# A change to a kernel

A Trainium2 kernel in Tile. Each change is traced through the code before it is run; then its result is given, and at the end why.

## The inputs

From the reference program:

~~~python
kernel_name = 'mk_decoder_preln_d2_seqx_r4_3a4373'
~~~

The reference program's inputs, by name, type and shape:

~~~text
x: float32 [16, 112, 256]
ctx_1024: float32 [16, 375, 256]
L0_attn_Wq: float32 [256, 256]
L0_attn_bq: float32 [256]
L0_attn_Wk: float32 [256, 256]
L0_attn_bk: float32 [256]
L0_attn_Wv: float32 [256, 256]
L0_attn_bv: float32 [256]
L0_attn_Wo: float32 [256, 256]
L0_attn_bo: float32 [256]
L0_xattn_W_Q: float32 [256, 256]
L0_xattn_b_Q: float32 [256]
L0_xattn_W_K: float32 [256, 256]
L0_xattn_b_K: float32 [256]
L0_xattn_W_V: float32 [256, 256]
L0_xattn_b_V: float32 [256]
L0_xattn_W_O: float32 [256, 256]
L0_xattn_b_O: float32 [256]
L0_ffn_gate_w: float32 [256, 16]
L0_ffn_gate_b: float32 [16]
L0_ffn_shared_wg: float32 [256, 128]
L0_ffn_shared_wu: float32 [256, 128]
L0_ffn_shared_wd: float32 [128, 256]
L0_ffn_experts_wg: float32 [16, 256, 128]
L0_ffn_experts_wu: float32 [16, 256, 128]
L0_ffn_experts_wd: float32 [16, 128, 256]
L1_attn_W_qkv: float32 [256, 3072]
L1_attn_W_out: float32 [1024, 256]
L1_xattn_g1: float32 [256]
L1_xattn_b1: float32 [256]
L1_xattn_g2: float32 [256]
L1_xattn_b2: float32 [256]
L1_xattn_Wq: float32 [256, 512]
L1_xattn_Wkv: float32 [256, 1024]
L1_xattn_Wout: float32 [512, 256]
L1_xattn_bout: float32 [256]
L1_ffn_router_w: float32 [256, 8]
L1_ffn_router_b: float32 [8]
L1_ffn_w_c_fc: float32 [8, 256, 1024]
L1_ffn_b_c_fc: float32 [8, 1, 1024]
L1_ffn_w_gate: float32 [8, 256, 1024]
L1_ffn_b_gate: float32 [8, 1, 1024]
L1_ffn_w_c_proj: float32 [8, 1024, 256]
L1_ffn_b_c_proj: float32 [8, 1, 256]
~~~

## The kernel

This version passes the check below. Parts that the changes do not touch are left out, as marked.

~~~python
from contextlib import ExitStack
import numpy as np
import concourse.bass as bass
import concourse.tile as tile
from concourse import mybir
from concourse._compat import with_exitstack
F32 = mybir.dt.float32
U32 = mybir.dt.uint32
AF = mybir.ActivationFunctionType
ALU = mybir.AluOpType
AX = mybir.AxisListType
PSUM = bass.MemoryType.PSUM
DRAM = bass.MemoryType.DRAM
B, L, D = 16, 112, 256
S = 375
KC = 125
NKC = S // KC
# ... lines 18 to 25 left out
EPS_Z = 1e-6
BIG = 1e30
def _constants():
    p = np.arange(128)
    idx = (np.float32(np.pi / 2) * np.arange(1, L + 1, dtype=np.float32) / np.float32(L)).astype(np.float32)
# ... lines 31 to 37 stand in the diff
    )
    rows = lambda r: np.broadcast_to(np.asarray(r, np.float32)[None, :], (128, len(r)))
# ... lines 40 to 47 stand in the diff
        "rev8": rows(E1 - np.arange(E1)),
# ... lines 49 to 55 stand in the diff
                ((p[:, None] + 128 * i) % E0 == np.arange(B * E0)[None, :] % E0)
                & ((p[:, None] + 128 * i) // E0 < np.arange(B * E0)[None, :] // E0)
                for i in range(2)
            ],
            axis=1,
        ),
        "same": p[:, None] % E0 == np.arange(E0)[None, :],
        "full": rows(BLK * np.arange(NT // BLK)),
        "lower": rows((np.arange(E0)[None, :] < np.arange(E0)[:, None]).ravel()),
        "io_blk": rows(np.arange(NB0)),
        "row_id": 2 * p[:, None] + np.concatenate([2 * L * np.arange(B) + k for k in range(2)])[None, :],
# ... lines 67 to 69 left out
    for name, a in parts.items():
        at[name] = (o, a.shape[1])
        out.append(np.asarray(a, np.float32))
        o += a.shape[1]
    return np.ascontiguousarray(np.concatenate(out, axis=1)), at
CONSTS, CONST_AT = _constants()
@with_exitstack
def tile_decoder(ctx: ExitStack, tc: tile.TileContext, t: dict, out: bass.AP):
    nc = tc.nc
    def pool(stack, name, bufs, **kw):
        return stack.enter_context(tc.tile_pool(name=name, bufs=bufs, **kw))
    cp = pool(ctx, "const", 1)
# ... lines 82 to 106 stand in the diff
            mm(o, l, r, start=(i == 0), stop=(i == len(terms) - 1))
    def bcast(ap, n):
        return ap.unsqueeze(len(ap.shape)).to_broadcast(list(ap.shape) + [n])
    def over(ap, n):
# ... lines 111 to 121 stand in the diff
    ident = const("ident")
    ones = const("ones")
    eps = cp.tile([128, 1], F32, tag="eps", name="eps")
    nc.gpsimd.memset(eps, EPS_LN)
    power = cp.tile([128, NKC], F32, tag="power", name="power")
    nc.gpsimd.memset(power, -0.5)
    def rows_of(w):
        return w.rearrange("(c p) n -> p c n", p=128)
    WR = 6144
    w_all = wp.tile([128, 3 * WR], F32, tag="w", name="w_all")
    def load_w(at, parts):
        views, o = [], at
        for w in parts:
            c, k = w.shape[0] // 128, w.shape[1]
            v = w_all[:, o : o + c * k].rearrange("p (c n) -> p c n", c=c)
            nc.sync.dma_start(v, rows_of(w))
# ... lines 138 to 177 stand in the diff
    cr = cp.tile([KC, B * NKC], F32, tag="cr", name="cr")
    cstack = ExitStack()
    cxp = pool(cstack, "cx", 2)
    def load_ctx(b):
        cx = cxp.tile([KC, NKC, D], F32, tag="cx", name="cx")
# ... lines 183 to 233 stand in the diff
    def norm_one(lp, b, keep=None, affine=None, dst=None):
        if keep is None:
            mv = sm.tile([L, 2], F32, tag="nmv", name="nmv", bufs=4)
            r = sm.tile([L, 1], F32, tag="nr", name="nr", bufs=4)
        else:
            mv, r = keep[0][:, b, :], keep[1][:, b : b + 1]
        xn = lp.tile([L, D], F32, tag="xn", name="xn", bufs=2) if dst is None else dst
        stats_of(mv, x[:, b, :])
        rstd_pow(r, mv[:, 1:2])
        normed(xn, x[:, b, :], mv[:, 0:1], r)
        if affine is not None:
            mv2 = sm.tile([L, 2], F32, tag="nmv", name="nmv", bufs=4)
            r2 = sm.tile([L, 1], F32, tag="nr", name="nr", bufs=4)
            stats_of(mv2, xn)
# ... lines 248 to 254 stand in the diff
                nc.vector.tensor_copy(
                    xnT[:, :, b * L : (b + 1) * L], pt[:, : 2 * L].rearrange("p (c l) -> p c l", l=L)
                )
            else:
                for c in range(2):
                    nc.scalar.activation(
                        xnT[:, c, b * L : (b + 1) * L],
                        pt[:, c * L : (c + 1) * L],
                        AF.Identity,
                        bias=vec(affine[1] + c),
                        scale=vec(affine[0] + c),
                    )
        return to_xnT
    def xT(c, b, n=1):
        return xnT[:, c, b * L : (b + n) * L]
    def top_two(lp, v, n, rev):
        nb = v.shape[1]
# ... lines 272 to 275 left out
        for k in range(2):
            m, at, oh = b1(f"m{k}"), b1(f"at{k}"), bn(f"oh{k}")
            eq = bn("eq")
            nc.vector.tensor_reduce(m, cur, AX.X, ALU.max)
# ... lines 280 to 284 left out
            if k == 0:
                cur = bn("rest")
                nc.vector.scalar_tensor_tensor(
# ... lines 288 to 291 left out
                    ALU.mult,
                    ALU.add,
# ... lines 294 to 297 left out
    for c in range(2):
        for i, n in enumerate(("wg", "wu")):
# ... lines 300 to 304 left out
    nc.sync.dma_start(e3[:, :, 512:], t["L0_ffn_experts_wd"].rearrange("e p n -> p e n"))
    w_sh = w_all[:, 2 * WR + 4096 : 2 * WR + 4864]
    for i, n in enumerate(("wg", "wu")):
        nc.sync.dma_start(
# ... lines 309 to 315 stand in the diff
    xrow = f0.tile([L, B, RW], F32, tag="xrow", name="xrow")
    lg = f0.tile([L, B, E0], F32, tag="lg", name="lg")
    fill = f0.tile([128, RW], F32, tag="fill", name="fill")
# ... lines 319 to 322 left out
    nc.gpsimd.tensor_copy(fill[:, D : D + 1], const("none_id"))
# ... lines 324 to 326 left out
    def swiglu(sp, pg, pu, n):
        sg = sp.tile([128, n], F32, tag=f"sg{n}", name="sg", bufs=3)
        nc.scalar.activation(sg, pg, AF.Silu)
        nc.vector.tensor_tensor(sg, sg, pu, ALU.mult)
        return sg
    cxs = {b: load_ctx(b) for b in range(2)}
    with ExitStack() as ph:
        lp = pool(ph, "a0", 2)
        l1 = pool(ph, "a0one", 1)
        wq, wk, wv, wo = w_attn0
        attnT = l1.tile([128, 2, L, B], F32, tag="attnT", name="attnT")
# ... lines 338 to 461 stand in the diff
        one16 = const("one16")
        for i in range(2):
            nc.gpsimd.memset(qz[i], 0.0)
            nc.gpsimd.memset(mx[i], 0.0)
            nc.gpsimd.memset(va[i], 0.0)
            nc.gpsimd.memset(va[i][:, :, :, 16:17], 1.0)
            nc.vector.memset(kz[i], 0.0)
            nc.vector.tensor_scalar(
                kz[i].rearrange("p q s -> p (q s)"), kz[i].rearrange("p q s -> p (q s)"), one16, None, ALU.add
            )
        def spread(dst, src):
            for g in range(NQ):
                for i in range(4):
                    p = 64 * (g % 2) + 16 * i
                    nc.sync.dma_start(dst[32 * i : 32 * i + 16, g, :], src[p : p + 16, g // 2, :])
        cTs = {}
        def prep(b, part):
            if part == 0:
                if b + 2 < B:
                    cxs[b + 2] = load_ctx(b + 2)
                cT = lp.tile([128, 2, S], F32, tag="cT", name="cT", bufs=1)
                for c in range(2):
                    pt = bank()
# ... lines 485 to 494 left out
                pq = bank()
# ... lines 496 to 505 left out
            if part == 1:
                cT = cTs[b]
                kn = lp.tile([128, 2, S], F32, tag="kn", name="kn", bufs=1)
                for hf in range(2):
                    pk = bank()
# ... lines 511 to 513 left out
            if part == 2:
                cT = cTs.pop(b)
                for j in range(NKC):
                    pv = bank()
# ... lines 518 to 528 left out
        def scores(b, g):
            ps = [bank() for _ in range(4)]
# ... lines 531 to 560 left out
        def values(b, g, pr):
            po = bank()
# ... lines 563 to 574 left out
        def divide(b):
            oq = oqs.pop(b)
            pt = bank()
# ... lines 578 to 587 left out
        def out_T(b):
            o = os_.pop(b)
            oT = lp.tile([128, 2, L], F32, tag="oT", name="oT")
            pt = bank()
# ... lines 592 to 595 left out
        def out_proj(b, oT):
            po = bank()
# ... lines 598 to 602 left out
        def logits(b):
            pl = bank()
# ... lines 605 to 614 left out
        def shared_down(g, act):
            for j in range(2):
                po = bank()
# ... lines 618 to 623 left out
        with tc.manual_schedule(engines={mybir.EngineType.PE}):
# ... lines 625 to 632 left out
            for n, (b, g) in enumerate(quads):
# ... lines 634 to 639 left out
                if b:
# ... lines 641 to 648 left out
                    if g == 3:
                        out_proj(b - 1, oT.pop(b - 1))
# ... lines 651 to 654 left out
                if behind is not None:
# ... lines 656 to 659 left out
            late.pop(0)()
# ... lines 661 to 669 left out
            late.pop(0)()
            logits(B - 1)
            a3 = shared_up(3)
            shared_down(3, a3)
    w_qkv = load_w(2 * WR, [t["L1_attn_W_qkv"][i] for i in range(3)])
# ... lines 675 to 681 stand in the diff
            nc.scalar.activation(lgf, lgf, AF.Exp, scale=-1.0)
            nc.vector.tensor_scalar(lgf, lgf, 1.0, None, ALU.add)
            nc.vector.reciprocal(lgf, lgf)
            (oh0, v0), (oh1, v1) = top_two(l1, lg, E0, const("rev16", L))
            flat = lambda a: a.rearrange("p b n -> p (b n)")
            both = one([L, B * E0], "both")
            nc.vector.tensor_add(both, flat(oh0), flat(oh1))
            pc = bank()
            for i in range(2):
                mm(pc[:, i * L : (i + 1) * L], both[:, i * 128 : (i + 1) * 128], ones[:L, :L], start=True, stop=True)
            cnt = one([128, 2, L], "cnt")
            nc.vector.tensor_copy(cnt.rearrange("p i l -> p (i l)"), pc[:, : 2 * L])
            pr = bank()
            later = const("later").rearrange("p (i n) -> p i n", i=2)
            mm_sum(
                pr[:L, : B * E0],
                [(const("before", L), both)] + [(cnt[:, i, :], later[:, i, :]) for i in range(2)],
            )
            pn = bank()
            mm_sum(pn[:L, :E0], [(cnt[:, i, :], const("same")) for i in range(2)])
            nt = one([L, E0, NT // BLK], "nt")
            nc.vector.tensor_tensor(
                nt, over(const("full", L), E0), bcast(pn[:L, :E0], NT // BLK), ALU.is_lt
            )
            nb, sb, end = one([L, E0], "nb"), one([L, E0], "sb"), one([L, E0], "end")
# ... lines 707 to 723 left out
            tot = one([L, B], "tot")
# ... lines 725 to 765 left out
            def turn(j):
                pt = bank()
                for c in range(2):
                    nc.tensor.transpose(pt[:, c * BLK : (c + 1) * BLK], xbs[j][:, c * 128 : (c + 1) * 128], ident)
                xTs[j] = lp.tile([128, 2 * BLK], F32, tag="bxT", name="bxT", bufs=3)
                nc.vector.tensor_copy(xTs[j], pt[:, : 2 * BLK])
# ... lines 772 to 780 left out
            def turn_act(j):
                pt = bank()
# ... lines 783 to 785 left out
            def down(j):
                xb = xbs.pop(j)
                po = bank()
# ... lines 789 to 791 left out
                to = lp.tile([BLK, 1], U32, tag="to", name="to", bufs=4)
# ... lines 793 to 798 left out
            for n in range(NB0 + 3):
                if n < NB0:
                    fetch(n + 5)
                    turn(n)
# ... lines 803 to 808 left out
    f0s.close()
    ffn1_units = [(hb, e) for hb in range(2) for e in range(E1)]
    def load_ffn1(n):
        if n < len(ffn1_units):
            e = ffn1_units[n][1]
            w_ffn1[n] = load_w(
                (n + 1) % 2 * WR, [t["L1_ffn_w_c_fc"][e], t["L1_ffn_w_gate"][e], t["L1_ffn_w_c_proj"][e]]
# ... lines 816 to 819 left out
    lg1 = cp.tile([L, B, E1], F32, tag="lg1", name="lg1")
    prob = [cp.tile([L, B], F32, tag=f"prob{k}", name=f"prob{k}") for k in range(2)]
    row = [cp.tile([L, B], U32, tag=f"row{k}", name=f"row{k}") for k in range(2)]
# ... lines 823 to 829 stand in the diff
        bs = slice(4 * q, 4 * q + 4)
        (oh0, v0), (oh1, v1) = top_two(lp, lg1[:, bs, :], E1, const("rev8", L))
        p0, ex = prob[0][:, bs], prob[1][:, bs]
        nc.vector.tensor_sub(ex, v1, v0)
        nc.scalar.activation(ex, ex, AF.Exp)
        nc.vector.tensor_scalar(p0, ex, 1.0, None, ALU.add)
        nc.vector.reciprocal(p0, p0)
# ... lines 837 to 843 stand in the diff
            b1 = lambda name: lp.tile([L, 4], F32, tag=f"rt_{name}", name=name, bufs=1)
            tmp = lp.tile([L, 4, E1], F32, tag="rt_tmp", name="tmp", bufs=1)
            for k in range(2):
                pos, ei, ok, rf = b1(f"pos{k}"), b1(f"ei{k}"), b1(f"ok{k}"), b1(f"rf{k}")
                o3 = (oh0, oh1)[k]
                nc.vector.tensor_tensor(
                    tmp, o3, pc[:L, 4 * k * E1 : 4 * (k + 1) * E1].rearrange("p (b n) -> p b n", n=E1), ALU.mult
                )
                nc.vector.tensor_reduce(pos, tmp, AX.X, ALU.add)
                nc.vector.tensor_tensor(tmp, o3, over(const("io8", L), 4), ALU.mult)
                nc.vector.tensor_reduce(ei, tmp, AX.X, ALU.add)
                nc.vector.tensor_scalar(ok, pos, CAP - 0.5, None, ALU.is_lt)
                nc.vector.tensor_scalar(pos, pos, float(CAP - 1), None, ALU.min)
                nc.vector.scalar_tensor_tensor(rf, ei, float(HS), pos, ALU.mult, ALU.add)
                nc.vector.tensor_tensor(row[k][:, bs], rf, const("base", L)[:, bs], ALU.add)
                nc.vector.scalar_tensor_tensor(pos, ei, float(CAP), pos, ALU.mult, ALU.add)
                nc.vector.scalar_tensor_tensor(pos, pos, 1.0, ok, ALU.add, ALU.mult)
                nc.vector.tensor_scalar(place[k][:, bs], pos, -1.0, None, ALU.add)
        return places
    def dispatch1(lp, b):
        slots = const("slots", L)
        dm = lp.tile([L, E1 * CAP], F32, tag="dm", name="dm", bufs=2)
        d1 = lp.tile([L, E1 * CAP], F32, tag="d1", name="d1", bufs=1)
        nc.vector.tensor_scalar(d1, slots, place[0][:, b : b + 1], None, ALU.is_equal)
        nc.vector.scalar_tensor_tensor(dm, slots, place[1][:, b : b + 1], d1, ALU.is_equal, ALU.add)
# ... lines 869 to 875 stand in the diff
            if c:
                nc.scalar.copy(dst, src)
            else:
                nc.vector.tensor_copy(dst, src)
# ... lines 880 to 886 stand in the diff
        late = []
        def evac(n, dst, src):
            if n % 2:
                nc.scalar.copy(dst, src)
            else:
                nc.vector.tensor_copy(dst, src)
        def project(oT, w, n_c, b, **ln):
            po = bank()
            mm_sum(po[:L, :D], [(oT[:, c, :], w[:, c, :]) for c in range(n_c)])
            nc.vector.tensor_add(x[:, b, :], x[:, b, :], po[:L, :D])
            late.append(norm_one(lp, b, **ln))
        qk1, v1 = {}, {}
        def pieces1(g):
            p, u = g // 2, g % 2
            def qk_piece(i, m0):
                if (i, m0) == (0, 0):
                    qk1[g] = lp.tile([128, 2, 4, 2 * L], F32, tag="qk", name="qk")
                w = w_q if i == 0 else w_k
                pq = bank()
                for m in range(2):
                    c0 = (4 * u + m0 + m) * 128
                    mm_sum(
                        pq[:, m * 2 * L : (m + 1) * 2 * L],
                        [(w[:, c, c0 : c0 + 128], xT(c, 2 * p, 2)) for c in range(2)],
                    )
                src = pq[:, : 4 * L].rearrange("p (m l) -> p m l", m=2)
                dst = qk1[g][:, i, m0 : m0 + 2, :]
# ... lines 914 to 917 left out
            def v_piece(i):
                if i == 0:
                    v1[g] = lp.tile([L, 2, 512], F32, tag="v", name="v")
                pv = bank()
# ... lines 922 to 926 left out
        def scores1(g, i):
            ps = [bank() for _ in range(2)]
# ... lines 929 to 946 left out
        def turned1(pr):
            pT = lp.tile([L, 2, 4, L], F32, tag="pT", name="pT")
            for k in range(2):
                pt = bank()
# ... lines 951 to 955 left out
        def values1(g, i, pT):
# ... lines 957 to 959 left out
            po = bank()
# ... lines 961 to 977 left out
        def c_piece(b, c):
# ... lines 979 to 984 left out
            pt = bank()
# ... lines 986 to 990 left out
        def k_piece(b, m):
            if m == 0:
                kTs[b] = lp.tile([128, 4, S], F32, tag="qk", name="kt")
            pk = bank()
            mm_sum(pk[:, :S], [(wkv[:, c, m * 128 : (m + 1) * 128], cTs[b][:, c, :]) for c in range(2)])
            nc.scalar.copy(kTs[b][:, m, :], pk[:, :S])
        def v_piece(b, j):
            if j == 0:
                vs[b] = lp.tile([KC, NKC, 512], F32, tag="v", name="vt")
            pv = bank()
            mm_sum(pv[:KC, :], [(cTs[b][:, c, j * KC : (j + 1) * KC], wkv[:, c, 512:]) for c in range(2)])
            nc.vector.tensor_copy(vs[b][:, j, :], pv[:KC, :])
        def q_piece(g, m):
            if m == 0:
                qTs[g] = lp.tile([128, 4, 4 * L], F32, tag="qt", name="qt")
            pq = bank()
            mm_sum(pq[:, : 4 * L], [(wq[:, c, m * 128 : (m + 1) * 128], xT(c, 4 * g, 4)) for c in range(2)])
            nc.scalar.mul(qTs[g][:, m, :], pq[:, : 4 * L], 0.125)
        def scores(b, u):
            ps = [bank() for _ in range(4)]
# ... lines 1011 to 1023 left out
            for i in range(4):
                nc.vector.tensor_reduce(top[:, i : i + 1], ps[i][:L, :S], AX.X, ALU.max, negate=True)
                nc.scalar.activation(
# ... lines 1027 to 1029 left out
                    bias=top[:, i : i + 1],
                    scale=1.0,
# ... lines 1032 to 1038 left out
        def turned(pr):
            pT = lp.tile([KC, 12, L], F32, tag="pT", name="pT")
            for q in range(3):
                pt = bank()
# ... lines 1043 to 1050 left out
        def values(b, u, pT):
            if u == 0:
                oT2[b] = lp.tile([128, 4, L], F32, tag="oT", name="oT", bufs=2)
            po = bank()
# ... lines 1055 to 1088 left out
        with tc.manual_schedule(engines={mybir.EngineType.PE}):
# ... lines 1090 to 1092 left out
            with tc.issue_after(got):
                w_o, wkv, wq, wo = load_w(
# ... lines 1095 to 1104 left out
            for n, (g, i) in enumerate(units):
                nxt = scores1(*units[n + 1]) if n + 1 < len(units) else None
                pT = turned1(pr)
# ... lines 1108 to 1136 left out
            for n, (b, u) in enumerate(units):
                pT = turned(pr)
# ... lines 1139 to 1151 left out
                if u == 0 and b:
                    project(oT2.pop(b - 1), wo, 4, b - 1, keep=(mv1, r1))
# ... lines 1154 to 1169 left out
                values(b, u, pT)
        project(oT2.pop(B - 1), wo, 4, B - 1, keep=(mv1, r1))
        load_ffn1(1)
        flush(0)
        after.append(lambda: routed(B - 1))
        while after:
            after.pop(0)()
# ... lines 1177 to 1183 stand in the diff
        NJ = HF // 128
        SC = 88
        def hidden(n, j, hT):
            hb, e = ffn1_units[n]
            wf, wg, _ = w_ffn1[n]
            ps = [bank() for _ in range(2)]
            for p, w in zip(ps, (wf, wg)):
                mm_sum(
# ... lines 1192 to 1198 left out
            nc.scalar.activation(gt, ps[1][:, :HS], AF.Identity, bias=vec(n_v + e * NJ + j), scale=1.0)
            nc.vector.scalar_tensor_tensor(
                hT[:, j, :], ps[0][:, :HS], vec(12 + e * NJ + j), gt, ALU.add, ALU.mult
# ... lines 1202 to 1205 left out
        def outputs(n, hT):
            e = ffn1_units[n][1]
            wo = w_ffn1[n][2]
            oT = lp.tile([128, 2, HS], F32, tag="oT", name="oT")
            for m in range(2):
                po = bank()
# ... lines 1212 to 1214 left out
        def rows_out(n, oT):
            hb, e = ffn1_units[n]
            os_ = lp.tile([SC, 3, D], F32, tag="os", name="os")
            for c0, nc_ in ((0, 2), (2, 1)):
                pt = bank()
# ... lines 1220 to 1230 left out
        def collect(b):
            for k in range(2):
                got = lp.tile([L, D], F32, tag="got", name="got", bufs=4)
                nc.gpsimd.indirect_dma_start(
# ... lines 1235 to 1237 left out
                    in_offset=bass.IndirectOffsetOnAxis(ap=row[k][:, b : b + 1], axis=0),
                )
                nc.vector.scalar_tensor_tensor(
                    x[:, b, :], got, prob[k][:, b : b + 1], x[:, b, :], ALU.mult, ALU.add
# ... lines 1242 to 1244 left out
        for n in range(len(ffn1_units) + 1):
            last = n == len(ffn1_units)
            hT = None if last else lp.tile([128, NJ, HS], F32, tag="hT", name="hT")
            for j in range(1 if last else NJ):
                if not last:
                    hidden(n, j, hT)
                if j == 0 and behind is not None:
# ... lines 1252 to 1257 left out
                if j == 2 and behind is not None:
                    rows_out(behind[0], oT)
                    if n == E1:
                        for b in range(HB):
                            collect(b)
# ... lines 1263 to 1269 stand in the diff
    from concourse.bass_utils import run_bass_kernel_spmd as _run
    laid = {k: np.asarray(v) for k, v in inputs.items()}
    laid["L1_attn_W_qkv"] = laid["L1_attn_W_qkv"].reshape(D, 1024, 3).transpose(2, 0, 1)
    laid["consts"] = CONSTS
    nc = _bacc.Bacc("TRN2", target_bir_lowering=False, num_devices=1)
    arrays, args = {}, {}
    for name, a in laid.items():
        a = np.ascontiguousarray(a)
        arrays[f"in_{name}_dram"] = a
        args[name] = nc.dram_tensor(f"in_{name}_dram", a.shape, mybir.dt.from_np(a.dtype), kind="ExternalInput").ap()
    outs = [
        nc.dram_tensor(f"out_{i}_dram", shape, mybir.dt.from_np(np.dtype(dtype)), kind="ExternalOutput").ap()
        for i, (shape, dtype) in enumerate(_OUTS)
    ]
    with tile.TileContext(nc) as tc:
        tile_decoder(tc, args, *outs)
    r = _run(nc, [arrays], core_ids=[0])
    return r.results[0]["out_0_dram"]
~~~

## The check

Each version is built for the chip and then run in the instruction-level simulator with its race detector on. The run must end, and the outputs must be finite and agree with the reference within bounds. A version can fail by a data race, a semaphore race, a deadlock, NaN or inf, wrong values, a read of memory that it has not written, or a refusal by the build. The simulator fills memory that was never written with NaN and refuses most reads of bytes that still belong to an earlier tile. Tile gives a tile its slot at its first write; tiles of one tag take their slots in the order in which the code first writes them, while other ready work may be reordered; a deadlock over slots is found when the kernel is built. The race detector takes semaphore waits and drains, with what follows from them, as order. Queue order serves between TensorE's matmuls and transposes, except in the row-tile case below; on another engine it does not order a compute instruction's write after an earlier compute instruction's read, whatever the distance. It also counts as data races, when nothing orders them, two engines on one PSUM bank and 32-partition quadrant, reads included; two matmuls from different row tiles of one tiling mode into one bank and quadrant; and two Pool instructions in which different Q7 cores both read or both write the same 16 partitions, the cores being counted from each operand's start partition. A wait on an engine's compute instruction covers its earlier compute instructions. Most reads of SBUF or PSUM bytes last written under another tensor's name are refused, padding included.

## Change 1, to the kernel above

~~~diff
--- before.py
+++ after.py
@@ -31,7 +31,11 @@
     sin, cos = np.sin(idx), np.cos(idx)
     tok = np.zeros((128, 2), np.float32)
     tok[:L, 0], tok[:L, 1] = sin, cos
-    even = (p // 16) % 2 == 0
+    both = 14.0 * (tok[:L].astype(np.float64) @ tok[:L].astype(np.float64).T)
+    comp = np.zeros((128, L))
+    comp[:L] = both
+    total = np.zeros((128, 1))
+    total[:L, 0] = both.sum(axis=0)
     half = np.arange(8)
     block = np.concatenate(
         [p[:, None] // 16 == np.arange(128)[None, :] // 16, p[:, None] // 16 == half[None, :]], axis=1
@@ -40,8 +44,9 @@
     parts = {
         "ident": np.eye(128),
         "tok": tok,
-        "parity": np.stack([even * 0.25, ~even * 0.25], axis=1),
         "block": block,
+        "comp": comp,
+        "total": total,
         "before": p[:, None] < np.arange(L)[None, :],
         "ones": np.ones((128, 128)),
         "rev16": rows(E0 - np.arange(E0)),
@@ -49,7 +54,6 @@
         "io8": rows(np.arange(E1)),
         "slots": rows(np.arange(E1 * CAP)),
         "base": rows(CAP * (np.arange(B) % HB)),
-        "sincos": rows(np.concatenate([sin, cos])),
         "one16": (p[:, None] % 32 == 16),
         "later": np.concatenate(
             [
@@ -82,25 +86,10 @@
     xp = pool(ctx, "x", 1)
     sm = pool(ctx, "small", 3)
     wp = pool(ctx, "w", 1)
-    ps = {}
-    def psum_pools(singles=False):
-        stack = ExitStack()
-        kw = dict(space=PSUM, reuse_waits="tile")
-        if singles:
-            ps["T"] = ps["M"] = pool(stack, "psB", 8, **kw), "B"
-        else:
-            ps["S"] = pool(stack, "psS", 2, **kw), "S"
-            ps["T"] = pool(stack, "psT", 2, **kw), "T"
-            ps["M"] = pool(stack, "psM", 2, **kw), "M"
-        return stack
-    banks = psum_pools()
+    banks = pool(ctx, "ps", 8, space=PSUM, reuse_waits="tile")
     dr = pool(ctx, "dram", 1, space=DRAM)
-    def pair():
-        return ps["S"][0].tile([128, 2, 512], F32, tag=ps["S"][1], name="pS")
-    def bankT():
-        return ps["T"][0].tile([128, 512], F32, tag=ps["T"][1], name="pT")
-    def bankM():
-        return ps["M"][0].tile([128, 512], F32, tag=ps["M"][1], name="pM")
+    def bank():
+        return banks.tile([128, 512], F32, tag="B", name="pT")
     mm = nc.tensor.matmul
     def mm_sum(o, terms):
         for i, (l, r) in enumerate(terms):
@@ -111,11 +100,12 @@
         return ap.unsqueeze(1).to_broadcast([ap.shape[0], n, ap.shape[1]])
     x = xp.tile([L, B, D], F32, tag="x", name="x_res")
     xnT = xp.tile([128, 2, NT], F32, tag="xnT", name="xnT")
-    for g in range(4):
-        nc.sync.dma_start(x[:, 4 * g : 4 * g + 4, :], t["x"][4 * g : 4 * g + 4].rearrange("b l d -> l b d"))
     call = cp.tile([128, CONSTS.shape[1]], F32, tag="call", name="call")
-    first = CONST_AT["later"][0]
-    nc.scalar.dma_start(call[:, :first], t["consts"][:, :first])
+    early = CONST_AT["before"][0]
+    nc.scalar.dma_start(call[:, :early], t["consts"][:, :early])
+    def load_x(b, n):
+        nc.sync.dma_start(x[:, b : b + n, :], t["x"][b : b + n].rearrange("b l d -> l b d"))
+    load_x(0, 2)
     def const(name, p=128):
         o, n = CONST_AT[name]
         return call[:p, o : o + n]
@@ -138,40 +128,44 @@
             views.append(v)
             o += c * k
         return views
-    w_attn0 = load_w(2 * WR, [t["L0_attn_Wq"], t["L0_attn_Wk"], t["L0_attn_Wv"], t["L0_attn_Wo"]])
+    w_attn0 = load_w(2 * WR, [t[f"L0_attn_W{n}"] for n in "qkv"])
+    load_x(2, 2)
+    for g in range(1, 4):
+        load_x(4 * g, 4)
+    w_attn0 += load_w(2 * WR + 1536, [t["L0_attn_Wo"]])
     bV = cp.tile([KC, D], F32, tag="bV", name="bV")
-    nc.gpsimd.dma_start(bV, t["L0_xattn_b_V"].partition_broadcast(KC))
+    nc.sync.dma_start(bV, t["L0_xattn_b_V"].partition_broadcast(KC))
     gate_b = cp.tile([L, E0], F32, tag="gate_b", name="gate_b")
-    nc.gpsimd.dma_start(gate_b, t["L0_ffn_gate_b"].partition_broadcast(L))
+    nc.sync.dma_start(gate_b, t["L0_ffn_gate_b"].partition_broadcast(L))
     router_b = cp.tile([L, E1], F32, tag="router_b", name="router_b")
-    nc.gpsimd.dma_start(router_b, t["L1_ffn_router_b"].partition_broadcast(L))
+    nc.sync.dma_start(router_b, t["L1_ffn_router_b"].partition_broadcast(L))
     gate_w = cp.tile([128, 2, E0], F32, tag="gate_w", name="gate_w")
-    nc.gpsimd.dma_start(gate_w, rows_of(t["L0_ffn_gate_w"]))
+    nc.sync.dma_start(gate_w, rows_of(t["L0_ffn_gate_w"]))
     router_w = cp.tile([128, 2, E1], F32, tag="router_w", name="router_w")
-    nc.gpsimd.dma_start(router_w, rows_of(t["L1_ffn_router_w"]))
+    nc.sync.dma_start(router_w, rows_of(t["L1_ffn_router_w"]))
     bo2 = cp.tile([L, 2, D], F32, tag="bo2", name="bo2")
     for i, n in enumerate(("L0_attn_bo", "L0_xattn_b_O")):
-        nc.gpsimd.dma_start(bo2[:, i, :], t[n].partition_broadcast(L))
+        nc.sync.dma_start(bo2[:, i, :], t[n].partition_broadcast(L))
     n_h = E1 * HF // 128
     v_o = 12 + n_h
     n_v = v_o + 2 * E1
-    vs_ = ExitStack()
-    vp = pool(vs_, "vrows", 1)
-    vrow = vp.tile([n_v, 128], F32, tag="vrow", name="vrow")
-    for i, n in enumerate(
-        ("L0_xattn_b_Q", "L0_xattn_b_K", "L1_xattn_g1", "L1_xattn_b1", "L1_xattn_g2", "L1_xattn_b2")
-    ):
-        nc.gpsimd.dma_start(vrow[2 * i : 2 * i + 2, :], t[n].rearrange("(r c) -> r c", c=128))
-    nc.gpsimd.dma_start(vrow[v_o:, :], t["L1_ffn_b_c_proj"].rearrange("e o (r c) -> (e o r) c", c=128))
-    nc.gpsimd.dma_start(vrow[12:v_o, :], t["L1_ffn_b_c_fc"].rearrange("e o (r c) -> (e o r) c", c=128))
-    grow = vp.tile([n_h, 128], F32, tag="grow", name="grow")
-    nc.gpsimd.dma_start(grow, t["L1_ffn_b_gate"].rearrange("e o (r c) -> (e o r) c", c=128))
     vT = cp.tile([128, n_v + n_h], F32, tag="vT", name="vT")
-    pv = bankT()
-    nc.tensor.transpose(pv[:, :n_v], vrow, ident[:n_v, :n_v])
-    nc.tensor.transpose(pv[:, n_v : n_v + n_h], grow, ident[:n_h, :n_h])
-    nc.vector.tensor_copy(vT, pv[:, : n_v + n_h])
-    vs_.close()
+    def load_vectors(vp):
+        vrow = vp.tile([n_v, 128], F32, tag="vrow", name="vrow")
+        for i, n in enumerate(
+            ("L0_xattn_b_Q", "L0_xattn_b_K", "L1_xattn_g1", "L1_xattn_b1", "L1_xattn_g2", "L1_xattn_b2")
+        ):
+            nc.sync.dma_start(vrow[2 * i : 2 * i + 2, :], t[n].rearrange("(r c) -> r c", c=128))
+        nc.sync.dma_start(vrow[v_o:, :], t["L1_ffn_b_c_proj"].rearrange("e o (r c) -> (e o r) c", c=128))
+        nc.sync.dma_start(vrow[12:v_o, :], t["L1_ffn_b_c_fc"].rearrange("e o (r c) -> (e o r) c", c=128))
+        grow = vp.tile([n_h, 128], F32, tag="grow", name="grow")
+        nc.sync.dma_start(grow, t["L1_ffn_b_gate"].rearrange("e o (r c) -> (e o r) c", c=128))
+        def turn():
+            pv = bank()
+            nc.tensor.transpose(pv[:, :n_v], vrow, ident[:n_v, :n_v])
+            nc.tensor.transpose(pv[:, n_v : n_v + n_h], grow, ident[:n_h, :n_h])
+            nc.vector.tensor_copy(vT, pv[:, : n_v + n_h])
+        return turn
     def vec(i):
         return vT[:, i : i + 1]
     cmv = cp.tile([KC, B * NKC, 2], F32, tag="cmv", name="cmv")
@@ -183,51 +177,12 @@
         nc.sync.dma_start(cx, t["ctx_1024"][b].rearrange("(c p) d -> p c d", p=KC))
         return cx
     w_xattn0 = load_w(2 * WR + 2048, [t[f"L0_xattn_W_{n}"] for n in "QKVO"])
-    def rstd_of(mv, shape, tag):
-        r = sm.tile(shape, F32, tag=f"rstd{tag}", name="rstd", bufs=2)
-        nc.scalar.activation(r, mv[:, :, 1], AF.Sqrt, bias=eps[: shape[0]], scale=1.0)
-        nc.vector.reciprocal(r, r)
-        return r
     def stats_of(mv, src):
         st = sm.tile([src.shape[0], 6], F32, tag=f"st{src.shape[0]}", name="st", bufs=4)
         nc.vector.bn_stats(st, src)
         nc.vector.bn_aggr(mv, st)
     def normed(dst, src, mv, r):
         nc.vector.tensor_scalar(dst, src, mv, r, ALU.subtract, ALU.mult)
-    def layernorm(lp, keep=None, also=None, affine=None):
-        mv = sm.tile([L, B, 2], F32, tag="mv", name="mv", bufs=2)
-        for b in range(B):
-            stats_of(mv[:, b, :], x[:, b, :])
-        r = rstd_of(mv, [L, B], "x")
-        for g in range(4):
-            xn = keep[:, 4 * g : 4 * g + 4, :] if keep is not None else lp.tile([L, 4, D], F32, tag="xn", name="xn")
-            for i in range(4):
-                b = 4 * g + i
-                normed(xn[:, i, :], x[:, b, :], mv[:, b, 0:1], r[:, b : b + 1])
-                if also is not None:
-                    also(b, xn[:, i, :])
-            if affine is not None:
-                mv2 = sm.tile([L, 4, 2], F32, tag="mv2", name="mv2", bufs=2)
-                for i in range(4):
-                    stats_of(mv2[:, i, :], xn[:, i, :])
-                r2 = rstd_of(mv2, [L, 4], "2")
-                for i in range(4):
-                    normed(xn[:, i, :], xn[:, i, :], mv2[:, i, 0:1], r2[:, i : i + 1])
-            for c in range(2):
-                pt = bankT()
-                for i in range(4):
-                    nc.tensor.transpose(
-                        pt[:, i * L : (i + 1) * L], xn[:, i, c * 128 : (c + 1) * 128], ident[:L, :L]
-                    )
-                dst = xnT[:, c, g * 4 * L : (g + 1) * 4 * L]
-                if affine is not None:
-                    nc.scalar.activation(
-                        dst, pt[:, : 4 * L], AF.Identity, bias=vec(affine[1] + c), scale=vec(affine[0] + c)
-                    )
-                elif c == 0:
-                    nc.vector.tensor_copy(dst, pt[:, : 4 * L])
-                else:
-                    nc.scalar.copy(dst, pt[:, : 4 * L])
     def rstd_pow(r, var):
         nc.gpsimd.tensor_scalar(r, var, EPS_LN, None, ALU.add)
         nc.gpsimd.tensor_tensor(r, r, power[: r.shape[0], : r.shape[1]], ALU.pow)
@@ -248,7 +203,7 @@
             rstd_pow(r2, mv2[:, 1:2])
             normed(xn, xn, mv2[:, 0:1], r2)
         def to_xnT():
-            pt = bankT()
+            pt = bank()
             for c in range(2):
                 nc.tensor.transpose(pt[:, c * L : (c + 1) * L], xn[:, c * 128 : (c + 1) * 128], ident[:L, :L])
             if affine is None:
@@ -309,7 +264,7 @@
             w_sh[:, i * 256 : (i + 1) * 256].rearrange("p (c n) -> p c n", c=2), rows_of(t[f"L0_ffn_shared_{n}"])
         )
     nc.sync.dma_start(w_sh[:, 512:], t["L0_ffn_shared_wd"])
-    nc.sync.dma_start(call[:, first:], t["consts"][:, first:])
+    nc.sync.dma_start(call[:, early:], t["consts"][:, early:])
     RW = D + 2
     f0s = ExitStack()
     f0 = pool(f0s, "f0keep", 1)
@@ -338,124 +293,152 @@
         bqkv = l1.tile([L, 3, D], F32, tag="bqkv", name="bqkv")
         for i, n in enumerate(("bq", "bk", "bv")):
             nc.scalar.dma_start(bqkv[:, i, :], t[f"L0_attn_{n}"].partition_broadcast(L))
-        sin_p, cos_p = const("tok", L)[:, 0:1], const("tok", L)[:, 1:2]
-        sc = const("sincos").rearrange("p (s l) -> p s l", s=2)
-        block = const("block")
-        layernorm(lp)
-        def part1(b):
+        turn_vectors = load_vectors(l1)
+        tok, block = const("tok", L), const("block")
+        heads = lambda a: a.rearrange("p (f h) -> p f h", f=2)
+        qks, vas, tots, qfs, kvs, outs = {}, {}, {}, {}, {}, {}
+        def norm0(b):
+            mv = sm.tile([L, 2], F32, tag="nmv", name="nmv", bufs=4)
+            r = sm.tile([L, 1], F32, tag="nr", name="nr", bufs=4)
+            xn = lp.tile([L, D], F32, tag="xn", name="xn", bufs=3)
+            stats_of(mv, x[:, b, :])
+            rstd_pow(r, mv[:, 1:2])
+            normed(xn, x[:, b, :], mv[:, 0:1], r)
             nc.gpsimd.tensor_add(x[:, b, :], x[:, b, :], bo2[:, 0, :])
-            ps = pair()
-            mm_sum(ps[:L, 0, :D], [(xT(c, b), wq[:, c, :]) for c in range(2)])
-            mm_sum(ps[:L, 0, D:], [(xT(c, b), wk[:, c, :]) for c in range(2)])
-            mm_sum(ps[:L, 1, :D], [(xT(c, b), wv[:, c, :]) for c in range(2)])
+            return xn
+        def norm0_T(b, xn):
+            pt = bank()
+            for c in range(2):
+                nc.tensor.transpose(pt[:, c * L : (c + 1) * L], xn[:, c * 128 : (c + 1) * 128], ident[:L, :L])
+            nc.scalar.copy(xnT[:, :, b * L : (b + 1) * L], pt[:, : 2 * L].rearrange("p (c l) -> p c l", l=L))
+        def project0(b):
+            pqk, pv = bank(), bank()
+            for i, w in enumerate((wq, wk)):
+                mm_sum(pqk[:L, i * D : (i + 1) * D], [(xT(c, b), w[:, c, :]) for c in range(2)])
+            mm_sum(pv[:L, :D], [(xT(c, b), wv[:, c, :]) for c in range(2)])
             qk = lp.tile([L, 32, 16], F32, tag="qk", name="qk", bufs=3)
             qkf = qk.rearrange("p h d -> p (h d)")
-            nc.vector.tensor_tensor(qkf, ps[:L, 0, :], bqkv[:, 0:2, :].rearrange("p i d -> p (i d)"), ALU.add)
-            va = lp.tile([L, 2, 136], F32, tag="va", name="va", bufs=3)
-            nc.vector.tensor_tensor(
-                va[:, :, :128],
-                ps[:L, 1, :D].rearrange("p (h d) -> p h d", h=2),
-                bqkv[:, 2, :].rearrange("p (h d) -> p h d", h=2),
-                ALU.add,
-            )
-            nc.gpsimd.memset(va[:, :, 128:], 1.0)
+            nc.vector.tensor_tensor(qkf, pqk[:L, :], bqkv[:, 0:2, :].rearrange("p i d -> p (i d)"), ALU.add)
             top = sm.tile([L, 32], F32, tag="a0top", name="top")
             nc.vector.tensor_reduce(top, qk, AX.X, ALU.max)
+            va = lp.tile([L, D], F32, tag="va", name="va", bufs=4)
+            nc.vector.tensor_tensor(va, pv[:L, :D], bqkv[:, 2, :], ALU.add)
             nc.gpsimd.tensor_tensor(qk, qk, bcast(top, 16), ALU.subtract)
             nc.scalar.activation(qkf, qkf, AF.Exp)
-            tot = sm.tile([L, 32], F32, tag="a0tot", name="tot")
-            nc.vector.tensor_reduce(tot, qk, AX.X, ALU.add)
-            nc.vector.reciprocal(tot, tot)
-            nc.gpsimd.tensor_tensor(qk, qk, bcast(tot, 16), ALU.mult)
-            return qk, va
-        def part2(b, qk, va):
+            qks[b], vas[b] = qk, va
+        def features(b):
+            qk, va = qks.pop(b), vas[b]
             q = qk[:, :16, :].rearrange("p h d -> p (h d)")
             k = qk[:, 16:, :].rearrange("p h d -> p (h d)")
-            kf = lp.tile([L, 4, D], F32, tag="kf", name="kf")
-            ck = lp.tile([L, D], F32, tag="ck", name="ck")
-            nc.vector.tensor_scalar(ck, k, -1.0, 1.0, ALU.mult, ALU.add)
-            for i, src in enumerate((k, ck)):
-                nc.vector.tensor_scalar(kf[:, 2 * i, :], src, sin_p, None, ALU.mult)
-                nc.vector.tensor_scalar(kf[:, 2 * i + 1, :], src, cos_p, None, ALU.mult)
-            pq = bankT()
-            for hf in range(2):
-                nc.tensor.transpose(pq[:, hf * L : (hf + 1) * L], q[:, hf * 128 : (hf + 1) * 128], ident[:L, :L])
-            pq3 = pq[:, : 2 * L].rearrange("p (h l) -> p h l", l=L)
-            qf = lp.tile([128, 2, 4, L], F32, tag="qf", name="qf")
-            cq = lp.tile([128, 2, L], F32, tag="cq", name="cq")
-            nc.scalar.activation(cq, pq3, AF.Copy, bias=1.0, scale=-1.0)
+            qs = lp.tile([L, 2, D], F32, tag="qs", name="qs")
             for s in range(2):
-                nc.vector.tensor_tensor(qf[:, :, s, :], pq3, over(sc[:, s, :], 2), ALU.mult)
-                nc.gpsimd.tensor_tensor(qf[:, :, 2 + s, :], cq, over(sc[:, s, :], 2), ALU.mult)
-            kv = lp.tile([128, 2, 4, 136], F32, tag="kv", name="kv")
-            for hf in range(2):
-                pk = pair()
-                for i in range(4):
-                    o = (i % 2) * 136
-                    mm(
-                        pk[:, i // 2, o : o + 136],
-                        kf[:, i, hf * 128 : (hf + 1) * 128],
-                        va[:, hf, :],
-                        start=True,
-                        stop=True,
-                    )
-                for br in range(2):
-                    nc.vector.tensor_tensor(
-                        kv[:, hf, 2 * br : 2 * br + 2, :],
-                        pk[:, br, :272].rearrange("p (s n) -> p s n", s=2),
-                        over(block, 2),
-                        ALU.mult,
-                    )
-            return qf, kv
-        def part3(b, qf, kv):
-            po = pair()
-            for br in range(2):
-                for hf in range(2):
-                    mm_sum(
-                        po[:L, br, hf * 136 : (hf + 1) * 136],
-                        [(qf[:, hf, 2 * br + s, :], kv[:, hf, 2 * br + s, :]) for s in range(2)],
-                    )
-            o4 = po[:L, :, :272].rearrange("p r (h n) -> p r h n", n=136)
-            z = sm.tile([L, 2, 2, 8], F32, tag="z", name="z")
-            nc.vector.tensor_scalar(z, o4[:, :, :, 128:], EPS_Z, None, ALU.max)
+                nc.scalar.activation(qs[:, s, :], q, AF.Copy, scale=tok[:, s : s + 1])
+            pq = bank()
+            for f in range(2):
+                for s in range(2):
+                    o = (2 * f + s) * L
+                    nc.tensor.transpose(pq[:, o : o + L], qs[:, s, f * 128 : (f + 1) * 128], ident[:L, :L])
+            qf = lp.tile([128, 4, L], F32, tag="qf", name="qf")
+            nc.scalar.copy(qf.rearrange("p n l -> p (n l)"), pq[:, : 4 * L])
+            tot = sm.tile([L, 32], F32, tag="a0tot", name="tot", bufs=4)
+            nc.vector.tensor_reduce(tot, qk, AX.X, ALU.add)
+            rk = sm.tile([L, 16], F32, tag="a0rk", name="rk", bufs=2)
+            nc.vector.reciprocal(rk, tot[:, 16:])
+            rs = sm.tile([L, 2, 16], F32, tag="a0rs", name="rs", bufs=2)
+            nc.vector.tensor_tensor(rs, bcast(tok, 16), over(rk, 2), ALU.mult)
+            v2 = lp.tile([L, 2, 2, 136], F32, tag="v2", name="v2")
+            nc.gpsimd.tensor_copy(v2[:, :, :, 128:], rs.rearrange("p s (f h) -> p f s h", f=2))
+            for s, e in enumerate((nc.vector, nc.gpsimd)):
+                e.tensor_tensor(
+                    v2[:, :, s, :128].rearrange("p f (h m) -> p f h m", m=16),
+                    va.rearrange("p (f h m) -> p f h m", f=2, m=16),
+                    bcast(heads(rs[:, s, :]), 16),
+                    ALU.mult,
+                )
+            kv = lp.tile([128, 2, 2, 136], F32, tag="kv", name="kv")
+            for f in range(2):
+                pk = bank()
+                mm(
+                    pk[:, :272],
+                    k[:, f * 128 : (f + 1) * 128],
+                    v2[:, f].rearrange("p s n -> p (s n)"),
+                    start=True,
+                    stop=True,
+                )
+                nc.vector.tensor_tensor(
+                    kv[:, f], pk[:, :272].rearrange("p (s n) -> p s n", s=2), over(block, 2), ALU.mult
+                )
+            tots[b], qfs[b], kvs[b] = tot, qf, kv
+        def branches(b):
+            qf, kv, tot, va = qfs.pop(b), kvs.pop(b), tots.pop(b), vas.pop(b)
+            po, pc = bank(), bank()
+            for f in range(2):
+                mm_sum(po[:L, f * 136 : (f + 1) * 136], [(qf[:, 2 * f + s, :], kv[:, f, s, :]) for s in range(2)])
+            mm(pc[:L, :D], const("comp", L), va, start=True, stop=True)
+            o3 = po[:L, :272].rearrange("p (f n) -> p f n", n=136)
+            z = sm.tile([L, 2, 16], F32, tag="z", name="z")
+            zs = [heads(z[:, i, :]) for i in range(2)]
+            sq, zt = heads(tot[:, :16]), o3[:, :, 128:]
+            nc.vector.scalar_tensor_tensor(zs[0], sq, EPS_Z, zt, ALU.mult, ALU.max)
+            nc.vector.scalar_tensor_tensor(zs[1], sq, const("total", L), zt, ALU.mult, ALU.add)
+            nc.vector.scalar_tensor_tensor(zs[1], sq, EPS_Z, zs[1], ALU.mult, ALU.max)
             nc.vector.reciprocal(z, z)
+            sh = sm.tile([L, 2, 16], F32, tag="sh", name="sh")
+            nc.vector.tensor_add(sh[:, 0, :], z[:, 0, :], z[:, 1, :])
+            nc.vector.tensor_mul(sh[:, 1, :], tot[:, :16], z[:, 1, :])
             a = lp.tile([L, 2, D], F32, tag="a", name="a")
-            for br in range(2):
-                nc.vector.tensor_tensor(
-                    a[:, br, :].rearrange("p (h g m) -> p h g m", h=2, m=16),
-                    o4[:, br, :, :128].rearrange("p h (g m) -> p h g m", m=16),
-                    bcast(z[:, br], 16),
-                    ALU.mult,
-                )
+            nc.vector.tensor_tensor(
+                a[:, 0, :].rearrange("p (f h m) -> p f h m", f=2, m=16),
+                o3[:, :, :128].rearrange("p f (h m) -> p f h m", m=16),
+                bcast(heads(sh[:, 0, :]), 16),
+                ALU.mult,
+            )
+            nc.vector.tensor_tensor(
+                a[:, 1, :].rearrange("p (h m) -> p h m", m=16),
+                pc[:L, :D].rearrange("p (h m) -> p h m", m=16),
+                bcast(sh[:, 1, :], 16),
+                ALU.mult,
+            )
             nc.gpsimd.tensor_add(a[:, 0, :], a[:, 0, :], a[:, 1, :])
-            pt = bankT()
+            outs[b] = a
+        def out_T0(b):
+            a = outs.pop(b)
+            pt = bank()
             for c in range(2):
                 nc.tensor.transpose(pt[:, c * L : (c + 1) * L], a[:, 0, c * 128 : (c + 1) * 128], ident[:L, :L])
             nc.scalar.copy(attnT[:, :, :, b], pt[:, : 2 * L].rearrange("p (c l) -> p c l", l=L))
-        one, two = {}, {}
-        for i in range(B + 2):
-            if i < B:
-                one[i] = part1(i)
-            if 0 <= i - 1 < B:
-                two[i - 1] = part2(i - 1, *one.pop(i - 1))
-            if 0 <= i - 2:
-                part3(i - 2, *two.pop(i - 2))
-        n_l = L // B
-        for b in range(B):
-            po = bankM()
-            terms = [
-                (attnT[:, c, n_l * b : n_l * (b + 1), :].rearrange("p l b -> p (l b)"), wo[:, c, :]) for c in range(2)
-            ]
-            mm_sum(po[:L, :D], terms)
-            nc.vector.tensor_add(x[:, b, :], x[:, b, :], po[:L, :D])
-    banks.close()
-    banks = psum_pools(singles=True)
+        with tc.manual_schedule(engines={mybir.EngineType.PE}):
+            xns = {b: norm0(b) for b in range(2)}
+            norm0_T(0, xns.pop(0))
+            for i in range(B + 3):
+                if i < B:
+                    project0(i)
+                if i + 2 < B:
+                    xns[i + 2] = norm0(i + 2)
+                if i + 1 < B:
+                    norm0_T(i + 1, xns.pop(i + 1))
+                if 0 <= i - 3:
+                    out_T0(i - 3)
+                if 0 <= i - 1 < B:
+                    features(i - 1)
+                if 0 <= i - 2 < B:
+                    branches(i - 2)
+                if i == 8:
+                    turn_vectors()
+            n_l = L // B
+            for b in range(B):
+                po = bank()
+                terms = [
+                    (attnT[:, c, n_l * b : n_l * (b + 1), :].rearrange("p l b -> p (l b)"), wo[:, c, :])
+                    for c in range(2)
+                ]
+                mm_sum(po[:L, :D], terms)
+                nc.vector.tensor_add(x[:, b, :], x[:, b, :], po[:L, :D])
     with ExitStack() as ph:
         lp = pool(ph, "x0", 2)
         l1 = pool(ph, "x0one", 1)
         wq, wk, wv, wo = w_xattn0
         NQ = 4
-        bank = bankT
         twice = lambda shape, name: [l1.tile(shape, F32, tag=f"{name}{i}", name=f"{name}{i}") for i in range(2)]
         kz, qz = twice([128, NQ, S], "kz"), twice([128, NQ, L], "qz")
         va, mx = twice([KC, NKC, 16, 32], "va"), twice([L, NQ, 4, 32], "mx")
@@ -675,7 +658,6 @@
     with ExitStack() as ph:
         lp = pool(ph, "f0", 2)
         l1 = pool(ph, "f0one", 1)
-        bank = bankT
         one = lambda shape, name: l1.tile(shape, F32, tag=name, name=name)
         with tc.manual_schedule(engines={mybir.EngineType.PE}):
             lgf = lg.rearrange("p b n -> p (b n)")
@@ -823,7 +805,7 @@
     place = [cp.tile([L, B], F32, tag=f"place{k}", name=f"place{k}") for k in range(2)]
     einT = [w_all[:, 2 * WR : 2 * WR + 2 * E1 * HS].rearrange("p (c e n) -> p c e n", c=2, e=E1)]
     def logits1(b):
-        pl = bankT()
+        pl = bank()
         mm_sum(pl[:L, :E1], [(xT(c, b), router_w[:, c, :]) for c in range(2)])
         nc.vector.tensor_tensor(lg1[:, b, :], pl[:L, :E1], router_b, ALU.add)
     def route1(lp, q):
@@ -837,7 +819,7 @@
         nc.vector.tensor_mul(ex, ex, p0)
         oh = [o.rearrange("p b n -> p (b n)") for o in (oh0, oh1)]
         def places():
-            pc = bankT()
+            pc = bank()
             before = const("before", L)
             mm_sum(pc[:L, : 4 * E1], [(before, oh[0])])
             mm_sum(pc[:L, 4 * E1 : 8 * E1], [(before, oh[1]), (ones[:L, :L], oh[0])])
@@ -869,7 +851,7 @@
         xn = lp.tile([L, D], F32, tag="xn", name="xn", bufs=2)
         normed(xn, x[:, b, :], mv1[:, b, 0:1], r1[:, b : b + 1])
         for c in range(2):
-            pe = bankT()
+            pe = bank()
             mm(pe[:, : E1 * CAP], xn[:, c * 128 : (c + 1) * 128], dm, start=True, stop=True)
             dst = einT[b // HB][:, c, :, b % HB * CAP : (b % HB + 1) * CAP]
             src = pe[:, : E1 * CAP].rearrange("p (e s) -> p e s", s=CAP)
@@ -880,7 +862,6 @@
     with ExitStack() as ph:
         lp = pool(ph, "a1", 2)
         w_q, w_k, w_v = w_qkv
-        bank = bankT
         bout = lp.tile([L, D], F32, tag="bout", name="bout", bufs=1)
         nc.gpsimd.dma_start(bout, t["L1_xattn_bout"].partition_broadcast(L))
         rows = lambda k: slice(64 * k, 64 * k + 64)
@@ -1177,7 +1158,6 @@
     cstack.close()
     with ExitStack() as ph:
         lp = pool(ph, "f1", 2)
-        bank = bankT
         e1T = lp.tile([128, 2, E1, HS], F32, tag="e1T", name="e1T", bufs=1)
         einT.append(e1T)
         eo = [dr.tile([E1 * HS, D], F32, tag=f"eo{hb}", name=f"eo{hb}") for hb in range(2)]
@@ -1263,7 +1243,6 @@
             behind = (n, hT)
         for b in range(HB, B):
             collect(b)
-    banks.close()
 _OUTS = [((B, L, D), "float32")]
 def kernel(**inputs):
     import concourse.bacc as _bacc
~~~

### Trace

1. The diff, in order.
 - Constants: `even`, `parity` and `sincos` go. `comp` [128,112] and `total` [128,1] come in after `block`.
 - PSUM: the pools S, T and M, then the later eight singles, become one pool `ps` with 8 buffers and tag "B". `bank()` replaces `pair`, `bankT` and `bankM`.
 - Constant load: the split moves from "later" to "before".
 - Loads: x goes through `load_x`, `Wo` loads separately, and several gpsimd DMAs move to sync.
 - `load_vectors(vp)` defers the vT transposes.
 - `rstd_of` and `layernorm` go.
 - Phase a0 is rewritten as norm0, norm0_T, project0, features, branches and out_T0, under a PE manual schedule.
 - Later phases lose `bank = bankT`, and the final `banks.close()` goes.

2. Constants. The visible order is ident, tok, block, comp, total, before, ones. So `call[:, :early]` holds the first five, and `call[:, early:]` holds the rest. Does a late constant get read before the second DMA is traced? `ones` is only sliced early on. The first printed late read is `const("none_id")`, which follows that DMA. Phase a0 reads ident, tok, block, comp and total, all early. `both` is 112×112, so `comp[:L] = both` fits, and `both.sum(axis=0)` has 112 entries for `total[:L, 0]`. The printed readers of `parity` and `sincos` are gone. Closed.

3. Loads. `load_w` returns a list, so `w_attn0 += load_w(...)` yields four views. Each 256×256 weight takes 2·256 = 512 columns, so three end at 2·WR+1536, where `Wo` starts. It ends at 2·WR+2048, where the xattn weights begin. `load_x` covers batches 0–1, 2–3, 4–7, 8–11 and 12–15, so all 16 are written. The DMAs moved to sync are plain copies or partition broadcasts from DRAM into F32 tiles. The Trainium skill restricts transpose, cast, accumulate and indirect DMAs by issuing path, and none of the DMAs moved here needs gpsimd.

4. vT. Could `vec` be read before `turn` is traced? `turn_vectors()` runs at `i == 8`, inside a0. The xattn biases and later affine norms are traced afterwards. `vrow` is filled at rows 0–11, 12 to v_o, and v_o to n_v, and `grow` is filled whole. Both live in `l1`, open until a0 ends. Closed by `if i == 8: turn_vectors()`.

5. Is the new algebra the old value? Softmax rows sum to 1 over 16 features, so Σ(1−q)(1−k) = 16−1−1+q·k = 14+q·k. The second branch is therefore the first plus 14·(tok·tokᵀ), which is `both`. This matrix is symmetric, so using it as the stationary operand gives `comp @ v`.
 k is left as exp, and 1/Σk is carried in `rs = tok * rk`, both in v and in the 8 normaliser columns. q is left as exp, so `po` is larger by sq = Σq.
 - `zs[0] = max(sq*EPS_Z, zt)` is sq times the old clamped z.
 - `zs[1] = sq*total + zt`, then clamped, is sq times the second z.
 - `sh[:,0] = z0+z1` multiplies the common numerator, and `sh[:,1] = sq*z1` multiplies `pc`.
 The sum equals the two old branches added. All angles lie in (0, π/2], so their difference has a nonnegative cosine and `total` is positive: no division by zero there.

6. Shapes. `bcast(tok,16)` and `over(rk,2)` are both [112,2,16]. `rs` permuted to p f s h is [112,2,2,8], matching `v2[:, :, :, 128:]`. The product views are [112,2,8,16]. Do the three v2 writes cover all 136 columns? Columns 128–135 come from the copy; columns 0–127 come from Vector for s=0 and Pool for s=1. Yes.
 `pk[:, :272]` is one bank, since 272·4 = 1088 B. `pq` uses 4·112 = 448 columns, and `pqk` exactly 512. `qf` index 2f+s matches both the transpose offset and the use in branches. `block` is 128+8 = 136 wide, matching kv.

7. Engine legality. Pool touches qk, top, rs, va, v2, x, bo2 and a, and in `rstd_pow` mv, r and `power`, all SBUF, so the PSUM ban holds. Each new Vector instruction has at most one PSUM tensor: zt in the two z instructions, o3 or pc in the products; the others have none. The per-partition `scale=tok[:, s:s+1]` on the ScalarE Copy is a [112,1] SBUF operand. The Trainium skill gives scale and bias as immediates or per-partition pointers, and the activation-table page says operands do not depend on which table is read.

8. Do the two groups in `po` damage each other? The second `start` clears the bank's bits but, as the PSUM page states, not its data. The first group has already ended, so its columns remain. The same holds for the q and k groups in `pqk`. Each bank has one reading engine: Vector for pqk, pv, pk, po and pc; ScalarE for pq and the pt banks of a0. Tile orders PE writes against those readers, and all a0 matmuls use full or start-0 operands, so row tiles do not enter.

9. Can slots deadlock with PE fixed in code order?
 - i=0: project0(0) takes two banks, norm0(2) uses the third xn slot, and norm0_T(1) takes one bank. xn(0) was already transposed before the loop.
 - i=5: project0(5) needs qk of batch 2, read by features(2) at i=3, and va of batch 1, read by branches(1) at i=3. norm0(7) needs xn of batch 4, transposed at i=3. out_T0(2) precedes branches(3), so `a` has its second slot. features(4) makes qf and kv second live copies; branches(3) then frees a pair.
 - i=18: only out_T0(15) remains, so all attnT columns exist before the output projection.
 tot has 4 slots and lives one trip longer than features. Banks per middle trip number 2+1+1+3+2 = 9 over 8 slots, but each drains through Vector or ScalarE work dependent only on earlier PE work. Even the last pair, po and pc, needs no later matmul. No cycle appears.

10. Norm and residual. `normed` reads x before Pool adds `bo2`; the order is tracked by tile accesses. `rstd_pow` takes [112,1] with `power[:112,:1]`, already memset. The final Vector add to x follows in the same tracked way.

11. Space. lp in a0 was 49,600 B per partition and becomes 33,792 B. vrow and grow, 512 B each, move into l1. The constants shrink by (2+224−113)·4 B = 452 B. Eight 2 KiB PSUM banks are exactly full, and no other PSUM pool is printed. The pool sits on `ctx`, so dropping both `banks.close()` calls leaves no dangling stack.

12. Left-out lines cannot be checked for remaining uses of `bankT` or `first`. Each printed use is converted, and `bank` is now defined at function level for all phases.

13. The forecast is a pass. The riskiest new access is v2, written by two engines and read by one matmul. Full coverage in step 6, with tracked dependencies, closes it. The rescaled normaliser is the main value risk, and `zs[1] = sq*total + zt` with its clamp closes it.

Verdict before the run: it passes the check (chance of passing: 88 in 100).

### Result

The version passed the check.

## Why change 1 passed

A near version read memory that it had not written, or went out of bounds:

~~~text
RuntimeError: Attempt to read data for sbuf tensor call_74 (id: 8) accessed memory that's uninitialized
~~~

From that version to this one:

~~~diff
--- before.py
+++ after.py
@@ -102,5 +102,5 @@
     xnT = xp.tile([128, 2, NT], F32, tag="xnT", name="xnT")
     call = cp.tile([128, CONSTS.shape[1]], F32, tag="call", name="call")
-    early, first = CONST_AT["before"][0], CONST_AT["later"][0]
+    early = CONST_AT["before"][0]
     nc.scalar.dma_start(call[:, :early], t["consts"][:, :early])
     def load_x(b, n):
@@ -265,5 +265,5 @@
         )
     nc.sync.dma_start(w_sh[:, 512:], t["L0_ffn_shared_wd"])
-    nc.sync.dma_start(call[:, first:], t["consts"][:, first:])
+    nc.sync.dma_start(call[:, early:], t["consts"][:, early:])
     RW = D + 2
     f0s = ExitStack()
~~~

The easiest place to break was the split load of `call`. The passing version loads `call[:, :early]` first and `call[:, early:]` later, with `early = CONST_AT["before"][0]`. One offset ends the first slice and starts the second, so every constant column is written.

The near version kept `first = CONST_AT["later"][0]` for the second slice and ended the first at `early`. In the printed order of `parts`, "before", "ones", "rev16", "rev8", "io8", "slots", "base" and "one16" lie between the two offsets, so nothing wrote them. The message names `call_74`, the `call` tile, as uninitialized. It names no reading instruction; likely the first reader in that gap is the `one16` scalar operand in the cross-attention setup.

The rule, stated in the task's check, is that a version can fail by a read of memory that it has not written. `ident`, `tok`, `block`, `comp` and `total`, the printed constants of the first phase, precede "before" and come with the first load.

The algebra also held: softmax rows over 16 features give 16−1−1+q·k for the second branch, and the constant `both`, 14.0 times the product of `tok[:L]` with its transpose, carries the 14; the q·k part stays in `po`.

On a chip. No chip run of this version is shown, and a pass in the simulator leaves that open.

The trace in hindsight. The forecast was right. Step 2 decided it: `call[:, :early]` and `call[:, early:]` leave no gap, the very fault of the near version.

Step 7 has a false clause: after naming zt, o3 and pc it says "the others have none". The adds into `qkf` and `va` read `pqk` and `pv`, and the `kv` product reads `pk`, all PSUM. Each still has one PSUM input, so the limit it tests holds. Step 13 calls `v2` "read by one matmul"; the loop over `f` issues two, one for each half of the tile, and the coverage found in step 6 serves both.

The space sums of step 11 recount correctly: 49,600, 33,792 and 452 bytes. So do the nine banks of step 9.

Step 12 left unseen uses of `bankT` or `first` open; the pass settles that, as well as the slot order of step 9 and the values of step 5.

To carry over. When a tile's load is split in two and the split point moves, check that both slices use the same new offset and that every column read before the second load lies in the first.
